# A change to a kernel

A Trainium2 kernel in raw Bass. Each change is traced through the code before it is run; then its result is given, and at the end why.

## The inputs

The reference program's inputs, by name, type and shape:

~~~text
x: float32 [2, 1024, 256]
ctx_1024: float32 [2, 77, 256]
mask_BxSxS2_ik1: int32 [2, 1024, 77]
L0_attn_Wq: float32 [256, 256]
L0_attn_Wk: float32 [256, 256]
L0_attn_Wv: float32 [256, 256]
L0_attn_rel_table: float32 [511, 16]
L0_attn_gamma: float32 [256]
L0_attn_beta: float32 [256]
L0_xattn_Wq: float32 [16, 256, 16]
L0_xattn_Wk: float32 [16, 256, 16]
L0_xattn_Wv: float32 [16, 256, 16]
L0_xattn_Wu: float32 [256, 256]
L0_xattn_bu: float32 [256]
L0_ffn_W1: float32 [8, 256, 1024]
L0_ffn_b1: float32 [8, 1024]
L0_ffn_W2: float32 [8, 1024, 256]
L0_ffn_b2: float32 [8, 256]
L0_ffn_gate_W: float32 [256, 8]
L0_ffn_shared_W: float32 [256, 256]
L0_ffn_shared_b: float32 [256]
L0_ffn_gamma: float32 [256]
L0_ffn_beta: float32 [256]
~~~

## The kernel

This version passes the check below. Parts that the changes do not touch are left out, as marked.

~~~python
from contextlib import ExitStack
import numpy as np
import concourse.bass as bass
from concourse import mybir
F32 = mybir.dt.float32
BF16 = mybir.dt.bfloat16
I32 = mybir.dt.int32
U32 = mybir.dt.uint32
ALU = mybir.AluOpType
ACT = mybir.ActivationFunctionType
AX = mybir.AxisListType
P = 128
B, S, D, H = 2, 1024, 256, 16
DH = D // H
NT = B * S // P
CP = S // P
KC = D // P
HG = 4
NG = H // HG
# ... lines 20 to 26 left out
CTX = 77
# ... lines 28 to 39 left out
CHUNK = 4
# ... lines 41 to 46 left out
def decoder_layer(nc, x, ctx_in, mask, wq, wk, wv, rel_rows, attn_g, attn_b, xwq, xwk, xwv, xwu, xbu,
# ... lines 48 to 53 left out
    with scope:
# ... lines 55 to 59 left out
        x_sb = sb("x_sb", [P, NT, D])
        xh_tag = sb("xh_tag", [P, NT, DX])
        xh = xh_tag[:, :, 0:D]
# ... lines 63 to 65 left out
        rstd = sb("rstd", [P, NT])
        shift = sb("shift", [P, NT])
# ... lines 68 to 72 left out
        before = sb("before", [P, P], BF16)
# ... lines 74 to 82 left out
        sizes = sb("sizes", [P, KC, 2, 4])[:, :, :, :]
        size = sb("size", [P, KC, 2])[:, :, :]
        size_prod = sb("size_prod", [P, KC])[:, :]
        head_bound = sb("head_bound", [1, H])[:, :]
# ... lines 87 to 96 left out
        head_rows = sb("head_rows", [P, 8])[:, :]
        counts = sb("counts", [CTX + 1, 2])[:, :]
        hide_max = sb("hide_max", [P, NT])
        k2_size = sb("k2_size", [P, KC])
# ... lines 101 to 107 left out
        class Region:
            def __init__(self, at):
                self.at = at // 4
            def take(self, shape, dt=F32):
# ... lines 112 to 117 left out
                sizes = dict(zip(names, shape[1:]))
# ... lines 119 to 168 left out
        q2_t = [None, r.take([P, KC, S])]
# ... lines 170 to 177 left out
        q2_t[0] = r.take([P, KC, S])
        x2_t = r.take([P, KC, 512])
# ... lines 180 to 209 left out
        ps = scope.enter_context(nc.psum_tensor("ps", [P, 8, 512], F32))
        x_in = [sem(f"x_in{b}") for b in range(B)]
        w_in, rel_in, table_fill, table_in = sem("w_in"), sem("rel_in"), sem("table_fill"), sem("table_in")
        ln_var, ln_std, dve_link = sem("ln_var"), sem("ln_std"), sem("dve_link")
# ... lines 214 to 223 left out
        half_in, o_half, o_out, o_tr, bias_read, dve_att = sem("half_in"), sem("o_half"), sem("o_out"), sem("o_tr"), sem("bias_read"), sem("dve_att")
# ... lines 225 to 233 left out
        x2_ps, x2_ready, q2_ps, q2_ready = sem("x2_ps"), sem("x2_ready"), sem("q2_ps"), sem("q2_ready")
        ctx_ps, ctx_ready, kv2_ps, kv2_ready = sem("ctx_ps"), sem("ctx_ready"), sem("kv2_ps"), sem("kv2_ready")
        hide_ready, hide_ps, hide_out = sem("hide_ready"), sem("hide_ps"), sem("hide_out")
        s2_ready, s2_free, pv2_done, o2_out = sem("s2_ready"), sem("s2_free"), sem("pv2_done"), sem("o2_out")
# ... lines 238 to 240 left out
        o2_ps, o2t_ready, u_ps, x2_added = sem("o2_ps"), sem("o2t_ready"), sem("u_ps"), sem("x2_added")
        w1_in, w2_in, sgw_in = sem("w1_in"), sem("w2_in"), sem("sgw_in")
        x3_ps, x3_ready, sg_ps, sg_read, sg_act, halved = (sem(n) for n in (
# ... lines 244 to 254 left out
        second_shift, second_ready = sem("second_shift"), sem("second_ready")
# ... lines 256 to 261 left out
        PB = 6
# ... lines 263 to 276 left out
        def needed(on, eng, which):
            eng.wait_ge(flag_set, which + 1)
# ... lines 279 to 282 left out
        def _(sp):
            def load_x(b):
                rows = x[b].rearrange("(a c o) f -> o a c f", c=CP, o=2)
                for o in range(2):
                    sp.dma_start(x_sb[64 * (1 - o):64 * (2 - o), CP * b:CP * (b + 1), :], rows[o]).then_inc(x_in[b], 16)
# ... lines 288 to 295 left out
            sp.dma_start(head_rows, consts["head_rows"]).then_inc(w_in, 16)
# ... lines 297 to 315 left out
            for b in range(B):
                sp.dma_start(shift_dram[b].rearrange("c h (a s) -> (c h) a s", a=2),
                             zeros[0:3 * H, :].bitcast(BF16).unsqueeze(1).to_broadcast([3 * H, 2, 512])).then_inc(zero_out, 16)
# ... lines 319 to 390 left out
            for b in range(B):
                with needed(nc.sync, sp, 1 + b):
                    sp.wait_ge(max2_split[b], 1)
                    for c in range(3):
                        at = CTX + 1 + H * c
                        sp.dma_start(hide_t[at:at + H, S * b:S * (b + 1)], neg_parts2[:, c, :]).then_inc(shift2_out[b], 16)
# ... lines 397 to 468 left out
        def _(pool):
# ... lines 470 to 477 left out
            for buf in range(2):
                nc.gpsimd.memset(v_grp[buf][:, :, :, DH:DH + 1], 1.0)
                nc.gpsimd.memset(v_grp[buf][:, :, :, DH + 1:32], 0.0).then_inc(pool_link, 1)
# ... lines 481 to 491 left out
            for b in range(B):
                for g in range(NG):
# ... lines 494 to 496 left out
                    nc.gpsimd.tensor_copy(v_grp[n % 2][:, :, :, 0:DH], values_of(b, g)).then_inc(vg_ready, 1)
# ... lines 498 to 518 left out
            for b in range(B):
                pool.wait_ge(*((xh_ready, NT + CP), (second_ready, CP))[b])
                shift_batch(b, xbu_sb).then_inc(x_shifted, 1)
            pool.wait_ge(xs_zero, 16 * 9)
            for ch in range(NT // CHUNK):
# ... lines 524 to 529 left out
                pool.wait_ge(sg_read, CHUNK * (ch + 1))
# ... lines 531 to 557 left out
        def _(act):
# ... lines 559 to 564 left out
            def natural(b):
                act.wait_ge(xt_ready[b], CP // 2)
                for k in range(KC):
                    for o in range(2):
                        src = xt_tile[:, k, S * b + 64 * (1 - o):S * b + 64 * (1 - o) + 1]
                        dst = xt_nat[:, k, S * b + o:S * b + o + 1]
                        nc.scalar.copy(dims(dst, [2, CP], [16, 64]), dims(src, [P, CP], [1, 64])).then_inc(nat_ready, 1)
# ... lines 572 to 579 left out
            def first_part(q):
# ... lines 581 to 583 left out
                nc.scalar.copy(parts[:, q % 4, 0, :], ps[:, qk_at[q] % PB, :]).then_inc(part0, 1)
            def second_part(q):
                act.wait_ge(rest1, q + 1)
                nc.scalar.copy(parts[:, q % 4, 1, :], rest[:, q % 4, :]).then_inc(part1, 1)
# ... lines 588 to 600 left out
            for stage in range(B * NG * NKT):
                for h in range(HG):
# ... lines 603 to 608 left out
                    nc.scalar.activation(probs_of(stage, h), ps[:, 2 * (u % 2):2 * (u % 2) + 2, :].rearrange("p a n -> p (a n)"),
                                         ACT.Exp, scale=float(D) ** -0.5).then_inc(s_free, 1)
            def turned_outputs(ch):
                for k in range(KC):
                    act.wait_ge(o2_ps, KC * ch + k + 1)
                    nc.scalar.copy(o2_t[:, k, :], ps[:, 6 + k, :]).then_inc(o2t_ready, 1)
            def turned_rows3(ch):
                for p in range(2):
                    act.wait_ge(x3_ps, 2 * ch + p + 1)
                    nc.scalar.copy(x3_t[:, :, 256 * p:256 * (p + 1)],
                                   ps[:, 6 + p, :].rearrange("p (k n) -> p k n", k=KC)).then_inc(x3_ready, 1)
            def shared_results(ch):
# ... lines 621 to 624 left out
                for t in range(CHUNK):
                    act.wait_ge(sg_ps, CHUNK * ch + t + 1)
                    nc.scalar.copy(logits[:, t, :], ps[:, 6 + t % 2, D:D + EXPERTS]).then_inc(gate_read, 1)
                    nc.scalar.copy(acc[:, CHUNK * ch + t, :], ps[:, 6 + t % 2, 0:D]).then_inc(sg_read, 1)
            def pair_weights(ch):
# ... lines 630 to 637 stand in the diff
                for hg in range(NG):
                    for pr in range(2):
                        u = 8 * ch + 2 * hg + pr
                        act.wait_ge(s2_ready, u + 1)
                        if pr == 0 and NG * ch + hg >= 2:
# ... lines 643 to 669 stand in the diff
            shared_results(3)
            pair_weights(3)
# ... lines 672 to 674 left out
            def turned_rows(j, buf, n):
                act.wait_ge(xs_ps, n)
                nc.scalar.copy(xs_t[:, buf, :, :], ps[:, 7, 0:KC * P].rearrange("p (k n) -> p k n", k=KC)).then_inc(xs_ready, 1)
# ... lines 678 to 689 left out
            with act.Fori(0, SURE) as i:
# ... lines 691 to 701 left out
        def _(dve):
            links = [0]
            def link(ins):
                links[0] += 1
                ins.then_inc(dve_link, 1)
                dve.wait_ge(dve_link, links[0])
# ... lines 708 to 717 left out
            def normalise(src, dst, b, eps):
# ... lines 719 to 729 left out
                for t in range(CP * b, CP * (b + 1)):
                    last = nc.vector.tensor_scalar(dst[:, t, :], src[:, t, :], mv[:, t, 0:1], rstd[:, t:t + 1],
                                                   ALU.subtract, ALU.mult)
                    last.then_inc(xh_ready, 1)
            for b in range(B):
                dve.wait_ge(x_in[b], 32)
                normalise(x_sb, xh, b, 1e-5)
# ... lines 737 to 750 left out
            def largest(q):
                kind, m, n = proj[qk_at[q]]
                nc.vector.tensor_reduce(sizes[:, m, "qk".index(kind), n:n + 1], parts[:, q % 4, 0, :], AX.X, ALU.max, apply_absolute_value=True)
            for q in range(len(qk_at)):
                first_rest(q)
                largest(q)
# ... lines 757 to 772 stand in the diff
                    n[0] += 1
                    ins.then_inc(s, 1)
                    dve.wait_ge(s, n[0])
                return linked
            def negated_parts(rows, banks, into, linked, done):
                linked(nc.vector.tensor_scalar(rows, ps[0:H, 4:4 + banks, :].rearrange("p a n -> p (a n)"), -1.0, None, ALU.mult))
                linked(nc.vector.tensor_copy(into[:, 0, :], rows))
                linked(nc.vector.tensor_tensor(rows, rows, into[:, 0, :], ALU.subtract))
                linked(nc.vector.tensor_copy(into[:, 1, :], rows))
                nc.vector.tensor_tensor(into[:, 2, :], rows, into[:, 1, :], ALU.subtract).then_inc(done, 1)
            with needed(nc.vector, dve, 0):
                dve.sem_inc(max_read, 2)
                with dve.Fori(0, NG) as g:
                    for b in range(B):
                        for h in range(HG):
                            for t in range(CP):
                                u = CP * (HG * b + h) + t
                                dve.wait_ge(max_ps, B * HG * CP * g + (u + 1))
                                nc.vector.tensor_reduce(row_max[:, CP * b + t, bass.ds(HG * g + h, 1)],
                                                        ps[:, 2 * (u % 2):2 * (u % 2) + 2, :].rearrange("p a n -> p (a n)"),
                                                        AX.X, ALU.max).then_inc(max_read, 1)
# ... lines 794 to 798 left out
            dve.sem_inc(o_half, 1)
            dve.sem_inc(o_out, 1)
# ... lines 801 to 810 stand in the diff
                n = NG * b + g
                dve.wait_ge(o_tr, n + 1)
                nc.vector.reciprocal(rden[:, :, :], turned[:, :, :, DH]).then_inc(dve_att, 1)
                dve.wait_ge(dve_att, 2 * n + 2)
                nc.vector.tensor_tensor(o_n[:, :, :, :], turned[:, :, :, 0:DH],
                                        rden[:, :, :].unsqueeze(3).to_broadcast([P, CP, HG, DH]), ALU.mult).then_inc(dve_att, 1)
                dve.wait_ge(dve_att, 2 * n + 3)
                nc.vector.tensor_tensor(heads_of(b, g), heads_of(b, g), o_n[:, :, :, :], ALU.add).then_inc(att_done, 1)
# ... lines 819 to 821 left out
            nc.vector.tensor_reduce(ctx_t[:, :, :, CTX:CTX + 1], ctx_t[:, :, :, 0:CTX], AX.X, ALU.add).then_inc(ctx_ready, 1)
            dve.wait_ge(work_zero, 1)
            nc.vector.tensor_copy(v2_sb[:, :, :, DH], counts[:, 0:1].unsqueeze(2).to_broadcast([CTX + 1, B, H]))
            dve.wait_ge(kv2_ps, 1)
            nc.vector.tensor_reduce(k2_size[:, :], ps[:, 6, 0:KC * B * CTX].rearrange("p (m n) -> p m n", m=KC),
                                    AX.X, ALU.max, apply_absolute_value=True)
            for m in range(KC):
                for j in range(H // KC):
                    last = nc.vector.tensor_scalar(k2_pad[:, :, H // KC * m + j, 0:CTX],
                                                   ps[:, 6, B * CTX * m:B * CTX * (m + 1)].rearrange("p (b t) -> p b t", b=B),
                                                   head_rows[:, j:j + 1], None, ALU.mult)
            last.then_inc(kv2_ready, 1)
            link(nc.vector.tensor_scalar(hide[:, :, 0:CTX], mask_sb, 0.0, NEG, ALU.is_equal, ALU.mult))
            link(nc.vector.tensor_reduce(hide_max[:, :], hide[:, :, 0:CTX], AX.X, ALU.max))
            nc.vector.tensor_scalar(hide[:, :, CTX], hide_max[:, :], -1.0, NEG, ALU.mult, ALU.add).then_inc(hide_ready, 1)
            dve.wait_ge(kv2_ps, 2)
            nc.vector.tensor_copy(v2_sb[:, :, :, 0:DH], ps[0:CTX + 1, 6, :].rearrange("p (b h d) -> p b h d", b=B, h=H))\
                .then_inc(kv2_ready, 1)
            for g in range(NG):
# ... lines 841 to 849 left out
                outputs_out(0, g)
                dve.wait_ge(bias_tr, g + 1)
                for b in range(B):
                    if nv:
                        nc.vector.tensor_copy(heads_of(b, g)[:, 0:nv],
                                              ps[:, 6, 0:P * nv].rearrange("p (c h b d) -> p c h b d", c=nv, h=HG, b=B)[:, :, :, b, :])
                    const = ps[:, 7, 0:P].rearrange("p (h b d) -> p h b d", h=HG, b=B)[:, :, b, :]
# ... lines 857 to 863 stand in the diff
                    ins.then_inc(dve_pair, 1)
                    dve.wait_ge(dve_pair, PAIR_LINKS * g + n[0])
# ... lines 866 to 879 left out
                moments(xh, 1e-3)
                for j in range(2):
                    last = nc.vector.scalar_tensor_tensor(out=tile(xh, j), in0=tile(xh, j), scalar=pair_mv[:, j, 0:1],
                                                          in1=attn_g_sb, op0=ALU.subtract, op1=ALU.mult)
                link_pair(last)
                for j in range(2):
                    last = nc.vector.scalar_tensor_tensor(out=tile(x_sb, j), in0=tile(xh, j), scalar=pair_r[:, j:j + 1],
                                                          in1=tile(x_sb, j), op0=ALU.mult, op1=ALU.add)
                link_pair(last)
                moments(x_sb, 1e-5)
                for j in range(2):
                    nc.vector.tensor_scalar(pair_rows[:, j, :], tile(x_sb, j), pair_mv[:, j, 0:1], pair_r[:, j:j + 1],
                                            ALU.subtract, ALU.mult).then_inc(xh_ready, 1)
                assert n[0] == PAIR_LINKS
                dve.wait_ge(x2_ps, g + 1)
                nc.vector.tensor_copy(x2_t[:, :, 0:256], ps[:, 6, :].rearrange("p (k n) -> p k n", k=KC)).then_inc(x2_ready, 1)
                dve.wait_ge(q2_ps, g + 1)
# ... lines 897 to 908 stand in the diff
                        dve.wait_ge(max2_ps[b], t + 1)
                        ins = nc.vector.tensor_tensor(hidden_s.rearrange("p (g h) t -> p g h t", g=NG),
                                                      ps[:, 0:NG, 0:HG * CTX].rearrange("p g (h t) -> p g h t", h=HG),
                                                      hide[:, CP * b + t, 0:CTX].unsqueeze(1).unsqueeze(1).to_broadcast([P, NG, HG, CTX]),
                                                      ALU.add)
                        linked(ins)
                        dve.sem_inc(max2_read[b], 1)
                        linked(nc.vector.tensor_reduce(row_max2[:, t, :], hidden_s, AX.X, ALU.max))
                    nc.vector.tensor_scalar(row_max2, row_max2, -float(2 ** 90), None, ALU.max).then_inc(max2_done[b], 1)
                    dve.wait_ge(max2_tr[b], 1)
                    negated_parts(neg_max2, 2, neg_parts2, linked, max2_split[b])
# ... lines 920 to 927 left out
            def second_root(eps):
                inverse_root(rstd[:, CP:NT], mv[:, CP:NT, 1], eps, CP, link)
            def second_scaled():
                for t in second:
                    last = nc.vector.scalar_tensor_tensor(out=xh[:, t, :], in0=xh[:, t, :], scalar=mv[:, t, 0:1],
                                                          in1=attn_g_sb, op0=ALU.subtract, op1=ALU.mult)
                link(last)
            def second_added():
                for t in second:
                    last = nc.vector.scalar_tensor_tensor(out=x_sb[:, t, :], in0=xh[:, t, :], scalar=rstd[:, t:t + 1],
                                                          in1=x_sb[:, t, :], op0=ALU.mult, op1=ALU.add)
                link(last)
# ... lines 940 to 948 stand in the diff
                dve.wait_ge(pv2_done, n + 1)
                nc.vector.tensor_copy(o2_tr[:, n % 2, :], ps[:, 4, :]).then_inc(o2_out, 1)
            def divide(n):
                hg = n % NG
                dve.wait_ge(o2_tr_done, n + 1)
                turned2 = ps[:, 5, :].rearrange("p (t h e) -> p t h e", t=CHUNK, h=HG)
                link(nc.vector.reciprocal(rden2, turned2[:, :, :, DH]))
                nc.vector.tensor_tensor(o2[:, :, 64 * hg:64 * (hg + 1)].rearrange("p t (h d) -> p t h d", h=HG),
                                        turned2[:, :, :, 0:DH],
                                        rden2.unsqueeze(3).to_broadcast([P, CHUNK, HG, DH]), ALU.mult).then_inc(o2_div, 1)
            def add_cross(ch):
                dve.wait_ge(x_shifted, 2 + ch // 2)
                for p in range(2):
                    dve.wait_ge(u_ps, 2 * ch + p + 1)
                    xs = x_sb[:, CHUNK * ch + 2 * p:CHUNK * ch + 2 * p + 2, :]
                    nc.vector.tensor_tensor(xs, ps[:, 6 + p, :].rearrange("p (t f) -> p t f", t=2), xs, ALU.add).then_inc(x2_added, 1)
            def moments3(ch):
                dve.wait_ge(x2_added, 2 * ch + 2)
                tiles = range(CHUNK * ch, CHUNK * (ch + 1))
                for t in tiles:
                    last = nc.vector.bn_stats(stats[:, t, :], x_sb[:, t, :])
# ... lines 970 to 973 left out
            def root3(ch):
                rows = slice(CHUNK * ch, CHUNK * (ch + 1))
                inverse_root(rstd[:, rows], mv[:, rows, 1], 1e-5, CHUNK, link)
# ... lines 977 to 987 left out
            def first_largest(values, top, best, picked):
# ... lines 989 to 991 left out
                link(nc.vector.tensor_reduce(best, cand, AX.X, ALU.max))
# ... lines 993 to 1001 left out
            def place(ch):
                dve.wait_ge(rank_ps, ch + 1)
                link(nc.vector.tensor_tensor(pos, ps[:, 7, 0:CHUNK * EXPERTS].rearrange("p (t e) -> p t e", e=EXPERTS),
                                             region.unsqueeze(1).to_broadcast(e_names), ALU.add))
                dve.sem_inc(rank_read, 1)
                rows = slice(CHUNK * ch, CHUNK * (ch + 1))
                for k in range(2):
                    link(nc.vector.tensor_tensor(hit, picks[:, k, rows, :], pos, ALU.mult))
                    link(nc.vector.tensor_reduce(place_f[:, k, rows], hit, AX.X, ALU.add))
                dve.wait_ge(pair_ready, ch + 1)
                link(nc.vector.tensor_scalar(over_one, over[:, rows], 1.0, None, ALU.add))
                link(nc.vector.reciprocal(weight, over_one))
                link(nc.vector.tensor_tensor(xh_tag[:, rows, D + 3], over[:, rows], weight, ALU.mult))
                link(nc.vector.tensor_tensor(xh_tag[:, rows, D + 2], weight, xh_tag[:, rows, D + 3], ALU.subtract))
                nc.vector.tensor_copy(slot[:, :, rows], place_f[:, :, rows]).then_inc(slot_ready, 1)
                if ch == NT // CHUNK - 1:
                    return
                link(nc.vector.tensor_reduce(both_n, both.rearrange("p t e -> p e t"), AX.X, ALU.add))
# ... lines 1020 to 1033 stand in the diff
                    second_root(1e-3)
                    leave(n)
# ... lines 1036 to 1039 left out
                    second_moments(x_sb)
# ... lines 1041 to 1043 left out
                    second_normalised()
                    divide(n + 2)
                else:
                    if ch != 2:
                        divide(n - 1)
                    if ch >= 2:
                        place(ch - 2)
                    add_cross(ch - 1)
                    moments3(ch - 1)
                    leave(n)
                    root3(ch - 1)
                    divide(n)
                    normalise3(ch - 1)
                    leave(n + 1)
                    divide(n + 1)
# ... lines 1059 to 1064 stand in the diff
            add_cross(3)
            moments3(3)
# ... lines 1067 to 1069 left out
            place(3)
            dve.wait_ge(count_ps, 1)
            link(nc.vector.tensor_tensor(full, thresholds, ps[:, 6, 0:EXPERTS].unsqueeze(2).to_broadcast([P, EXPERTS, NT]), ALU.is_lt))
            link(nc.vector.tensor_reduce(tiles_of, full, AX.X, ALU.add))
            link(nc.vector.tensor_tensor(full[:, :, 0:EXPERTS], tri, tiles_of.unsqueeze(1).to_broadcast([P, EXPERTS, EXPERTS]),
                                         ALU.mult))
            link(nc.vector.tensor_reduce(base, full[:, :, 0:EXPERTS], AX.X, ALU.add))
# ... lines 1077 to 1079 left out
            nc.vector.tensor_reduce(ended_n, ended, AX.X, ALU.add)
            link(nc.vector.tensor_tensor(ended_x, ended, tiles_of.unsqueeze(1).to_broadcast(by_tile), ALU.mult))
            link(nc.vector.tensor_reduce(ended_w, ended_x, AX.X, ALU.add))
# ... lines 1083 to 1085 left out
            link(nc.vector.tensor_scalar(expert_rank, expert_rank, float(EXPERTS), None, ALU.add))
# ... lines 1087 to 1090 left out
            link(nc.vector.tensor_reduce(last_f, run_f, AX.X, ALU.add))
# ... lines 1092 to 1164 left out
            def finish(n):
# ... lines 1166 to 1169 left out
                nc.vector.tensor_tensor(x_sb[:, rows, :], x_sb[:, rows, :], y_in[:, rows, :], ALU.add).then_inc(out_ready, 1)
            for n, (first, end) in enumerate(ROUNDS):
# ... lines 1172 to 1180 left out
                r = rstd[:, first:end]
# ... lines 1182 to 1184 left out
                nc.vector.scalar_tensor_tensor(out=shift[:, rows], in0=mv[:, rows, 0], scalar=-1.0, in1=r, op0=ALU.mult, op1=ALU.mult)\
                    .then_inc(out_moments, 1)
                if n >= 1:
                    finish(n - 1)
            finish(len(ROUNDS) - 1)
# ... lines 1190 to 1199 stand in the diff
                pe.wait_ge(xh_ready, 2 * pair + 2)
                if pair >= 2:
                    b, n = divmod(pair - 2, CP // 2)
                    pe.wait_ge(xt_ready[b], n + 1)
                for k in range(KC):
                    for j in range(2):
                        last = nc.tensor.transpose(ps[:, 6 + pair % 2, 256 * k + P * j:256 * k + P * (j + 1)],
                                                   xh[:, 2 * pair + j, P * k:P * (k + 1)], ident[:, :])
                last.then_inc(xt_ps, 1)
            def project(c):
# ... lines 1210 to 1221 left out
                bank = ps[:, c % PB, :]
                if kind == "v":
                    for j in range(2):
                        t = S * m + P * (2 * n + j)
                        for k in range(KC):
                            last = nc.tensor.matmul(bank[:, D * j:D * (j + 1)], xt_nat[:, k, t:t + P], wv_sb[:, k, :],
                                                    start=(k == 0), stop=(k == KC - 1))
                else:
                    w, src = (wq_sb, xt_tile) if kind == "q" else (wk_sb, xt_nat)
                    for k in range(KC):
                        last = nc.tensor.matmul(bank, w[:, k, P * m:P * (m + 1)], src[:, k, 512 * n:512 * (n + 1)],
# ... lines 1233 to 1237 left out
                project(c)
            for pair in range(CP // 2, NT // 2):
# ... lines 1240 to 1246 stand in the diff
            def turn_maxima(maxima, tiles, into):
                for t in range(tiles):
                    last = nc.tensor.transpose(ps[0:H, 4 + t // 4, P * (t % 4):P * (t % 4 + 1)], maxima[:, t, :], ident[:, :])
                last.then_inc(into, 1)
            with needed(nc.tensor, pe, 0):
                with pe.Fori(0, NG) as g:
# ... lines 1253 to 1264 left out
            def context(part):
# ... lines 1266 to 1291 left out
                if part in (3, 4):
                    if part == 4:
                        pe.wait_ge(hide_out, 1)
                    bank = ps[0:CTX + 1, 6, :].bitcast(BF16)
# ... lines 1296 to 1313 left out
            def values(stage, part):
# ... lines 1315 to 1320 left out
                if kt == 0 and at == 0:
                    pe.wait_ge((o_half, o_out)[half], n + 1)
# ... lines 1323 to 1331 left out
            def attention(b, g, buf):
# ... lines 1333 to 1344 left out
                def bias(jt):
# ... lines 1346 to 1360 left out
                def beside(st, half):
                    if st == 1 and half == 0 and 1 <= n <= NG:
                        turn_bias(n - 1)
                    if st == 2 and n > 0:
                        if half == 0 and n <= NG:
                            pe.wait_ge(bias_read, n)
                        if half == 0 and b == 1:
                            pe.wait_ge(q2_ready, g + 1)
# ... lines 1369 to 1373 left out
                    if b == 1 and (st, half) == (6, 1):
# ... lines 1375 to 1380 left out
                        last.then_inc(x2_ps, 1)
                    if b == 1 and st == 7:
                        if half == 0:
                            pe.wait_ge(x2_ready, g + 1)
                        for k in range(KC):
                            last = nc.tensor.matmul(ps[:, 7, 256 * half:256 * (half + 1)], xwq_sb[:, k, P * half:P * (half + 1)],
                                                    x2_t[:, k, 0:256], start=(k == 0), stop=(k == KC - 1))
                        if half == 1:
                            last.then_inc(q2_ps, 1)
# ... lines 1390 to 1400 left out
            pe.sem_inc(q2_ready, 1)
            for b in range(B):
                for g in range(NG):
                    attention(b, g, g % 2)
# ... lines 1405 to 1410 stand in the diff
            def scores2(ch, hg, pr):
                b, i = divmod(ch, 2)
                u = 8 * ch + 2 * hg + pr
# ... lines 1414 to 1416 left out
                for hh in range(2):
                    h = HG * hg + 2 * pr + hh
                    bank = ps[0:CTX + 1, 2 * (u % 2) + hh, :]
                    nc.tensor.matmul(bank, k2_pad[:, b, h, :], q2_t[b][:, h // 8, at], start=True, stop=False)
                    last = nc.tensor.matmul(bank, pick[:, h, :], hide_t[0:CTX + 1 + 3 * H, 512 * ch:512 * (ch + 1)],
                                            start=False, stop=True)
                last.then_inc(s2_ready, 1)
            def values2(n):
                ch, hg = divmod(n, NG)
                if n >= 1:
                    pe.wait_ge(o2_out, n)
                pe.wait_ge(s2_free, 2 * n + 2)
                for h in range(HG):
                    last = nc.tensor.matmul(ps[32 * h:32 * h + 32, 4, :], v2_sb[:, ch // 2, HG * hg + h, :],
                                            probs2[:, hg % 2, h, :], start=True, stop=True, tile_position=(0, 32 * h))
                last.then_inc(pv2_done, 1)
            def turn2(n):
                pe.wait_ge(o2_out, n + 1)
                if n >= 1:
                    pe.wait_ge(o2_div, n)
                for t in range(CHUNK):
                    last = nc.tensor.transpose(ps[:, 5, P * t:P * (t + 1)], o2_tr[:, n % 2, P * t:P * (t + 1)], ident[:, :])
                last.then_inc(o2_tr_done, 1)
# ... lines 1440 to 1446 stand in the diff
                    pe.wait_ge(rank_read, ch)
                for k in range(KC):
                    for t in range(CHUNK):
                        last = nc.tensor.transpose(ps[:, 6 + k, P * t:P * (t + 1)], o2[:, t, P * k:P * (k + 1)], ident[:, :])
                    last.then_inc(o2_ps, 1)
            def add_product(ch):
                pe.wait_ge(o2t_ready, KC * (ch + 1))
                for p in range(2):
                    for t in range(2):
                        for k in range(KC):
                            last = nc.tensor.matmul(ps[:, 6 + p, D * t:D * (t + 1)], o2_t[:, k, P * (2 * p + t):P * (2 * p + t + 1)],
                                                    xwu_sb[:, k, :], start=(k == 0), stop=(k == KC - 1))
                    last.then_inc(u_ps, 1)
            def turn_rows(first, bank_free, done):
                for p in range(2):
                    pe.wait_ge(*bank_free[p])
                    for k in range(KC):
                        for j in range(2):
                            last = nc.tensor.transpose(ps[:, 6 + p, 256 * k + P * j:256 * k + P * (j + 1)],
                                                       xh[:, first + 2 * p + j, P * k:P * (k + 1)], ident[:, :])
# ... lines 1467 to 1472 stand in the diff
                    if ch == 0:
                        pe.wait_ge(sgw_in, 32)
                    pe.wait_ge(x3_ready, 2 * (ch + 1))
                for t in range(2 * p, 2 * p + 2):
                    if p == 1:
                        pe.wait_ge(sg_read, CHUNK * ch + t - 1)
# ... lines 1479 to 1482 left out
            def ranks(ch):
                pe.wait_ge(both_ready, ch + 1)
                pe.wait_ge(seen_ready, ch + 1)
                pe.wait_ge(sg_read, CHUNK * (ch + 1))
                if ch == 0:
                    pe.wait_ge(q2_ready, NG + 2 * KC + 1)
                n = CHUNK * EXPERTS
                flat = both.rearrange("p t e -> p (t e)")
                nc.tensor.matmul(ps[:, 7, 0:n], before[:, :], flat, start=True, stop=False)
                for t in range(1, CHUNK):
                    nc.tensor.matmul(ps[:, 7, EXPERTS * t:n], ones[:, :], flat[:, 0:n - EXPERTS * t], start=False, stop=False)
                nc.tensor.matmul(ps[:, 7, 0:n], ones[:, :], seen_bf[:, :].unsqueeze(1).to_broadcast([P, CHUNK, EXPERTS]),
# ... lines 1495 to 1501 stand in the diff
                for m in range(KC):
                    for k in range(KC):
                        last = nc.tensor.matmul(ps[:, 6 + m, :], xwq_sb[:, k, P * m:P * (m + 1)], x2_t[:, k, :],
                                                start=(k == 0), stop=(k == KC - 1))
                    last.then_inc(q2_ps, 1)
# ... lines 1507 to 1517 stand in the diff
                            pe.wait_ge(o2_div, 2 * NG)
                        for t in range(CP):
                            if t >= 1:
                                pe.wait_ge(max2_read[b], t)
                            for hg in range(NG):
                                last = nc.tensor.matmul(ps[:, hg, 0:HG * CTX], q2_t[b][:, hg // 2, P * t:P * (t + 1)],
                                                        k2_pad[:, b, HG * hg:HG * (hg + 1), 0:CTX], start=True, stop=True)
# ... lines 1525 to 1529 left out
                if ch % 2 == 1:
                    turn2(n - 1)
# ... lines 1532 to 1546 stand in the diff
                if ch >= 1:
                    rows3(ch - 1)
                turn2(n + 1)
                scores2(ch, 3, 1)
                values2(n + 2)
                if ch >= 1:
                    shared_and_gate(ch - 1, 0)
# ... lines 1554 to 1564 stand in the diff
            add_product(3)
            rows3(3)
# ... lines 1567 to 1569 left out
            pe.wait_ge(sg_read, CHUNK * (NT // CHUNK))
# ... lines 1571 to 1574 left out
            def turn_tile(buf, n, ready=None):
                pe.wait_ge(xs_landed[buf], n)
                if ready is not None:
# ... lines 1578 to 1581 left out
            def layer1(j, buf, ready, summed=None):
                e = nc.tensor.value_load(tile_expert[0:1, bass.ds(j, 1)], min_val=0, max_val=EXPERTS - 1)
                pe.wait_ge(xs_ready, ready)
                if summed is not None:
# ... lines 1586 to 1677 left out
~~~

## The check

Each version is built for the chip and then run in the instruction-level simulator with its race detector on. The run must end, and the outputs must be finite and agree with the reference within bounds. A version can fail by a data race, a semaphore race, a deadlock, NaN or inf, wrong values, a read of memory that it has not written, or a refusal by the build. The simulator fills memory that was never written with NaN and refuses most reads of bytes that still belong to an earlier tile. The race detector takes semaphore waits and drains, with what follows from them, as order. Queue order serves between TensorE's matmuls and transposes, except in the row-tile case below; on another engine it does not order a compute instruction's write after an earlier compute instruction's read, whatever the distance. It also counts as data races, when nothing orders them, two engines on one PSUM bank and 32-partition quadrant, reads included; two matmuls from different row tiles of one tiling mode into one bank and quadrant; and two Pool instructions in which different Q7 cores both read or both write the same 16 partitions, the cores being counted from each operand's start partition. A wait on an engine's compute instruction covers its earlier compute instructions. Most reads of SBUF or PSUM bytes last written under another tensor's name are refused, padding included.

## Change 1, to the kernel above

~~~diff
--- before.py
+++ after.py
@@ -630,8 +630,24 @@
                 act.wait_ge(both_ready, ch + 1)
                 pair = over[:, CHUNK * ch:CHUNK * (ch + 1)]
                 nc.scalar.activation(pair, pair, ACT.Exp).then_inc(pair_ready, 1)
+            def second_rows(i):
+                act.wait_ge(second_shift, 1)
+                for t in range(CP + CHUNK * i, CP + CHUNK * (i + 1)):
+                    nc.scalar.activation(xh[:, t, :], x_sb[:, t, :], ACT.Identity, scale=rstd[:, t:t + 1],
+                                         bias=shift[:, t:t + 1]).then_inc(second_ready, 1)
+            def second_columns(i):
+                for p in range(2):
+                    act.wait_ge(x2_ps, NG + 2 * i + p + 1)
+                    nc.scalar.copy(x2_t[:, :, 256 * p:256 * (p + 1)],
+                                   ps[:, 6 + p, :].rearrange("p (k n) -> p k n", k=KC)).then_inc(x2_ready, 1)
+            def second_queries(i):
+                for m in range(KC):
+                    act.wait_ge(q2_ps, NG + KC * i + m + 1)
+                    nc.scalar.copy(q2_t[1][:, m, 512 * i:512 * (i + 1)], ps[:, 6 + m, :]).then_inc(q2_ready, 1)
             for ch in range(NT // CHUNK):
                 b, i = divmod(ch, 2)
+                if ch == 2:
+                    turned_outputs(1)
                 if i == 0:
                     with needed(nc.scalar, act, 1 + b):
                         act.wait_ge(shift2_out[b], 48)
@@ -643,27 +659,23 @@
                             act.wait_ge(pv2_done, NG * ch + hg - 1)
                         nc.scalar.activation(probs2[:, hg % 2, 2 * pr:2 * pr + 2, :], ps[0:CTX + 1, 2 * (u % 2):2 * (u % 2) + 2, :],
                                              ACT.Exp, scale=float(DH) ** -0.5).then_inc(s2_free, 1)
-                        if ch == 0 and (hg, pr) == (3, 0):
-                            act.wait_ge(second_shift, 1)
-                            for t in range(CP, NT):
-                                nc.scalar.activation(xh[:, t, :], x_sb[:, t, :], ACT.Identity, scale=rstd[:, t:t + 1],
-                                                     bias=shift[:, t:t + 1]).then_inc(second_ready, 1)
                         if ch >= 2 and (hg, pr) == (0, 0):
                             pair_weights(ch - 2)
-                        if ch >= 1 and (hg, pr) == (0, 1):
+                        if ch % 2 == 1 and (hg, pr) == (0, 1):
                             turned_outputs(ch - 1)
+                        if ch == 1 and (hg, pr) in ((0, 1), (2, 1)):
+                            second_rows(hg // 2)
+                        if ch == 1 and (hg, pr) == (1, 1):
+                            second_columns(0)
+                        if ch == 1 and (hg, pr) == (2, 0):
+                            second_queries(0)
                         if ch >= 1 and (hg, pr) == (3, 0):
                             turned_rows3(ch - 1)
                 if ch >= 1:
                     shared_results(ch - 1)
-                if b == 0:
-                    for p in range(2):
-                        act.wait_ge(x2_ps, NG + 2 * i + p + 1)
-                        nc.scalar.copy(x2_t[:, :, 256 * p:256 * (p + 1)],
-                                       ps[:, 6 + p, :].rearrange("p (k n) -> p k n", k=KC)).then_inc(x2_ready, 1)
-                    for m in range(KC):
-                        act.wait_ge(q2_ps, NG + KC * i + m + 1)
-                        nc.scalar.copy(q2_t[1][:, m, 512 * i:512 * (i + 1)], ps[:, 6 + m, :]).then_inc(q2_ready, 1)
+                if ch == 1:
+                    second_columns(1)
+                    second_queries(1)
             turned_outputs(3)
             pair_weights(2)
             turned_rows3(3)
@@ -757,16 +769,18 @@
                 if q >= 1:
                     third_part(q - 1)
             third_part(len(qk_at) - 1)
-            def bound(scale, which, linked):
+            def bound_sizes():
                 nc.vector.tensor_tensor(size_prod, size[:, :, 0], size[:, :, 1], ALU.mult).then_inc(bound_in, 1)
+            def bound_flag(scale, which, bank, linked):
                 dve.wait_ge(bound_ps, which + 1)
-                linked(nc.vector.tensor_copy(head_bound, ps[0:1, 7, 0:H]))
+                linked(nc.vector.tensor_copy(head_bound, ps[0:1, bank, 0:H]))
                 linked(nc.vector.tensor_reduce(most[:, 0:1], head_bound, AX.X, ALU.max))
                 nc.vector.tensor_scalar(flags[:, which:which + 1], most[:, 0:1], BOUND / scale, None, ALU.is_gt)\
                     .then_inc(flag_set, 1)
             dve.wait_ge(part2, len(qk_at))
             link(nc.vector.tensor_reduce(size, sizes, AX.X, ALU.max))
-            bound(float(D) ** -0.5, 0, link)
+            bound_sizes()
+            bound_flag(float(D) ** -0.5, 0, 7, link)
             def link_on(s):
                 n = [0]
                 def linked(ins):
@@ -801,10 +815,12 @@
             def heads_of(b, g):
                 return xh[:, CP * b:CP * (b + 1), bass.ds(64 * g, 64)].rearrange("p t (h d) -> p t h d", h=HG)
             turned = ps[:, 6:8, :].rearrange("p a (c h e) -> p (a c) h e", c=4, h=HG)
-            def outputs_out(b, g):
+            def outputs_out(b, g, between=None):
                 n = NG * b + g
                 dve.wait_ge(half_in, n + 1)
                 nc.vector.tensor_copy(o_t[:, 0:512], ps[:, 4, :]).then_inc(o_half, 1)
+                if between is not None:
+                    between()
                 dve.wait_ge(p_free, NKT * n + (NKT + 2))
                 nc.vector.tensor_copy(o_t[:, 512:1024], ps[:, 5, :]).then_inc(o_out, 1)
             def group_outputs(b, g):
@@ -857,7 +873,11 @@
                     last = nc.vector.tensor_copy(heads_of(b, g)[:, nv:CP], const.unsqueeze(1).to_broadcast([P, CP - nv, HG, DH]))
                 last.then_inc(bias_read, 1)
                 group_outputs(0, g)
-            with dve.Fori(0, NG) as g:
+            def cross_sizes(n):
+                link(nc.vector.tensor_reduce(size[:, :, 0], sizes[:, :, 0, 0:n], AX.X, ALU.max))
+                link(nc.vector.tensor_copy(size[:, :, 1], k2_size[:, :]))
+                bound_sizes()
+            def pair_rows_of(g):
                 n = [0]
                 def link_pair(ins):
                     n[0] += 1
@@ -897,12 +917,15 @@
                 pair_q = ps[:, 7, :].rearrange("p (m n) -> p m n", m=KC)
                 nc.vector.tensor_reduce(sizes[:, :, 0, bass.ds(g, 1)], pair_q, AX.X, ALU.max, apply_absolute_value=True)
                 nc.vector.tensor_copy(q2_t[0][:, :, bass.ds(256 * g, 256)], pair_q).then_inc(q2_ready, 1)
+            with dve.Fori(0, NG - 1) as g:
+                pair_rows_of(g)
                 outputs_out(1, g)
                 group_outputs(1, g)
-            def cross_bound(b, n):
-                link(nc.vector.tensor_reduce(size[:, :, 0], sizes[:, :, 0, 0:n], AX.X, ALU.max))
-                link(nc.vector.tensor_copy(size[:, :, 1], k2_size[:, :]))
-                bound(float(DH) ** -0.5, 1 + b, link)
+            pair_rows_of(NG - 1)
+            outputs_out(1, NG - 1, lambda: cross_sizes(NG))
+            bound_flag(float(DH) ** -0.5, 1, 4, link)
+            group_outputs(1, NG - 1)
+            def cross_maxima(b):
                 with needed(nc.vector, dve, 1 + b):
                     linked = link_on(dve_max2[b])
                     for t in range(CP):
@@ -940,9 +963,10 @@
             def second_normalised():
                 nc.vector.scalar_tensor_tensor(out=shift[:, CP:NT], in0=mv[:, CP:NT, 0], scalar=-1.0, in1=rstd[:, CP:NT],
                                                op0=ALU.mult, op1=ALU.mult).then_inc(second_shift, 1)
-            def second_sizes():
-                dve.wait_ge(q2_ready, NG + 2 * KC + 1)
-                link(nc.vector.tensor_reduce(sizes[:, :, 0, 0:1], q2_t[1], AX.X, ALU.max, apply_absolute_value=True))
+            def second_sizes(i):
+                dve.wait_ge(q2_ready, NG + KC * (i + 1) + 1)
+                link(nc.vector.tensor_reduce(sizes[:, :, 0, i:i + 1], q2_t[1][:, :, 512 * i:512 * (i + 1)], AX.X, ALU.max,
+                                             apply_absolute_value=True))
             def leave(n):
                 if n >= 2:
                     dve.wait_ge(o2_tr_done, n - 1)
@@ -1020,14 +1044,16 @@
                 link(nc.vector.tensor_tensor(seen[:, :], seen[:, :], both_n, ALU.add))
                 nc.vector.tensor_copy(seen_bf[:, :], seen[:, :]).then_inc(seen_ready, 1)
             dve.wait_ge(seen_ready, 1)
-            cross_bound(0, NG)
+            cross_maxima(0)
             for ch in range(NT // CHUNK):
                 b, i = divmod(ch, 2)
                 n = NG * ch
                 if ch == 2:
-                    second_sizes()
+                    second_sizes(1)
+                    cross_sizes(2)
                     divide(n - 1)
-                    cross_bound(1, 1)
+                    bound_flag(float(DH) ** -0.5, 2, 4, link)
+                    cross_maxima(1)
                 if ch == 0:
                     dve.wait_ge(att_done, B * NG)
                     second_moments(xh)
@@ -1059,6 +1085,8 @@
                     leave(n + 2)
                     choose(ch - 1)
                     divide(n + 2)
+                    if ch == 1:
+                        second_sizes(0)
                 leave(n + 3)
             divide(15)
             place(2)
@@ -1190,10 +1218,10 @@
         @block.tensor
         def _(pe):
             pe.wait_ge(w_in, 16 * 5)
-            def head_bounds(which):
+            def head_bounds(which, bank):
                 pe.wait_ge(bound_in, which + 1)
                 for m in range(KC):
-                    last = nc.tensor.matmul(ps[0:1, 7, 8 * m:8 * m + 8], size_prod[:, m:m + 1], head_rows,
+                    last = nc.tensor.matmul(ps[0:1, bank, 8 * m:8 * m + 8], size_prod[:, m:m + 1], head_rows,
                                             start=True, stop=True)
                 last.then_inc(bound_ps, 1)
             def turn_pair(pair):
@@ -1240,7 +1268,7 @@
                 turn_pair(pair)
             for c in range(2, len(proj)):
                 if c == len(proj) - 2:
-                    head_bounds(0)
+                    head_bounds(0, 7)
                 project(c)
             pe.wait_ge(rest1, len(qk_at))
             pe.wait_ge(v_ready, len(v_at))
@@ -1405,6 +1433,8 @@
             values(B * NG * NKT - 2, 3)
             for part in range(4):
                 values(B * NG * NKT - 1, part)
+            pe.wait_ge(o_half, B * NG + 1)
+            head_bounds(1, 4)
             pe.wait_ge(q2_ready, NG + 1)
             for half in range(2):
                 turn_group(B * NG, half)
@@ -1440,7 +1470,7 @@
             def outputs(ch):
                 pe.wait_ge(o2_div, NG * (ch + 1))
                 if ch < 2:
-                    pe.wait_ge(q2_ready, NG + KC * (ch + 1) + 1)
+                    pe.wait_ge(q2_ready, NG + 2 * KC * ch + 1)
                 else:
                     pe.wait_ge(sg_read, CHUNK * ch)
                 if ch >= 1:
@@ -1467,6 +1497,8 @@
                     last.then_inc(done, 1)
             def rows3(ch):
                 ready = (xh_ready, NT + CP + CHUNK * (ch + 1))
+                if ch == 0:
+                    pe.wait_ge(q2_ready, NG + KC + 1)
                 turn_rows(CHUNK * ch, (ready, ready), x3_ps)
             def shared_and_gate(ch, p):
                 if p == 0:
@@ -1495,7 +1527,7 @@
                                  start=False, stop=True).then_inc(rank_ps, 1)
             def second_columns(i):
                 pe.wait_ge(second_ready, CHUNK * (i + 1))
-                free = ((sg_read, CHUNK * i), (sg_read, CHUNK * i)) if i else ((q2_ready, NG + 1), (q2_ready, NG + 1))
+                free = ((sg_read, CHUNK * i), (sg_read, CHUNK * i)) if i else ((x2_added, 1), (x2_added, 2))
                 turn_rows(CP + CHUNK * i, free, x2_ps)
             def second_queries(i):
                 pe.wait_ge(x2_ready, NG + 2 * (i + 1))
@@ -1507,11 +1539,13 @@
             for ch in range(NT // CHUNK):
                 b, i = divmod(ch, 2)
                 n = NG * ch
+                if ch == 2:
+                    turn2(n - 1)
+                    outputs(1)
+                    pe.wait_ge(o2_out, n)
+                    head_bounds(2, 4)
+                    add_product(1)
                 if i == 0:
-                    if ch == 2:
-                        turn2(n - 1)
-                        pe.wait_ge(q2_ready, NG + 2 * KC + 1)
-                    head_bounds(1 + b)
                     with needed(nc.tensor, pe, 1 + b):
                         pe.wait_ge(dve_att, 2 * B * NG + 1)
                         if b == 1:
@@ -1532,15 +1566,19 @@
                 if ch >= 2:
                     ranks(ch - 2)
                 scores2(ch, 0, 1)
-                if ch >= 1:
+                if ch % 2 == 1:
                     outputs(ch - 1)
                 scores2(ch, 1, 0)
-                if ch >= 1:
+                if ch % 2 == 1:
                     add_product(ch - 1)
                 scores2(ch, 1, 1)
                 values2(n)
+                if ch == 1:
+                    second_columns(0)
                 scores2(ch, 2, 0)
                 turn2(n)
+                if ch == 1:
+                    second_queries(0)
                 scores2(ch, 2, 1)
                 values2(n + 1)
                 scores2(ch, 3, 0)
@@ -1554,11 +1592,11 @@
                 turn2(n + 2)
                 if ch >= 1:
                     shared_and_gate(ch - 1, 1)
-                if b == 0:
-                    second_columns(i)
+                if ch == 1:
+                    second_columns(1)
                 values2(n + 3)
-                if b == 0:
-                    second_queries(i)
+                if ch == 1:
+                    second_queries(1)
             turn2(NG * 4 - 1)
             ranks(2)
             outputs(3)
~~~

### Trace

1. Hunks in order.
- ACT helpers `second_rows`, `second_columns` and `second_queries`, and `turned_outputs(1)` at ch 2: they touch xh, x_sb, rstd, shift, x2_t, q2_t[1], o2_t and banks 6/7.
- ACT loop: the second-batch work moves from ch 0/1 into ch 1. `turned_outputs(ch - 1)` stays only for odd ch.
- DVE `bound` is split into `bound_sizes` and `bound_flag(.., bank, ..)`, on bank 7 or 4.
- `outputs_out` gets `between`.
- The pair Fori runs NG-1 trips. The last trip is peeled and carries bound 1.
- `second_sizes(i)` works on halves. Ch 2 gets `cross_sizes(2)`, divide, `bound_flag` and `cross_maxima(1)`.
- PE `head_bounds(which, bank)`: bound 0 on bank 7, bounds 1 and 2 on bank 4.
- PE `outputs` gets a new q2_ready count, `rows3(0)` a new q2_ready wait, and `second_columns(0)` new x2_added waits.
- PE loop: `outputs(1)` and `add_product(1)` move to the head of ch 2. second_columns/queries(0) move into the middle of ch 1.

2. Bound 1. Is bank 4 free for `head_bounds(1, 4)`?
- `dve.sem_inc(o_half, 1)` plus eight `outputs_out` calls gives 9. PE waits `B * NG + 1` = 9, which is the last bank 4 copy.
- `between` runs `cross_sizes(NG)` after that copy and raises bound_in to 2. `head_bounds(1, 4)` waits for 2.
- DVE then copies `o_t[:, 512:1024]` from bank 5, while PE writes bank 4.
- DVE waits bound_ps 2, reads `ps[0:1, 4, 0:H]`, and raises flag_set to 2.
- The next writers of bank 4 are the maxima turn and `values2(0)`, both after `needed(nc.tensor, pe, 1)`, which waits flag_set 2. The read is closed.

3. The peeled pair. `pair_rows_of(NG - 1)` with a Python integer gives `dve_pair` waits of PAIR_LINKS * 3 + n, and `bass.ds(256 * 3, 256)` = columns 768 to 1023 of S = 1024. The indices are in range, and q2_ready reaches NG + 1 = 5 with PE's own increment.

4. Ch 0. PE waits for no second-batch work now. ACT only exponentiates. DVE runs `second_normalised()`, so second_shift = 1, and ends with `leave(3)`, so o2_out = 4. Do the Pool counts survive? `shift_batch(1, ..)` waits second_ready 8, now reached at ACT ch 1 (2,1). The first `add_cross` needing batch 1 is `add_cross(2)` in ch 3, where x_shifted must be 3. Nothing waits too early.

5. Ch 1, n = 4, PE side.
- `turn2(3)`, then `outputs(0)`: o2_div 4, q2_ready NG + 0 + 1 = 5, no rank wait at ch 0.
- `add_product(0)` waits o2t_ready 2 from ACT (0,1).
- `values2(4)` waits s2_free 10 and o2_out 4; both arrive.
- `second_columns(0)` waits second_ready 4 (ACT (0,1), tiles 8 to 11) and x2_added 1 and 2. DVE reaches `add_cross(0)` after `divide(3)`, and its producer `add_product(0)` is already issued. Those reads free banks 6 and 7.

6. Ch 1 continued.
- ACT (1,1) copies both banks and x2_ready = 6. PE `second_queries(0)` waits NG + 2 = 6. Before it, `turn2(4)` needs o2_out 5, and `leave(4)` needs pv2_done 5, issued before.
- ACT (2,0) raises q2_ready to 7. `rows3(0)` waits NG + KC + 1 = 7, so banks 6/7 are free for it. Its xh_ready comes from `normalise3(0)`, past `divide(4)`.
- `shared_and_gate(0, ..)` then fills 6/7. `second_columns(1)` waits second_ready 8 and sg_read 4. `second_queries(1)` waits x2_ready 8. ACT reads them in the same order after `shared_results(0)`.
- DVE `second_sizes(0)` waits q2_ready 7, after `divide(6)`. No cycle here.

7. Does the later read in `second_rows` meet an overwritten x_sb, rstd or shift? `moments3(0)` and `root3(0)` write rows 0 to 3 of mv and rstd, while the read is of rows 8 to 15. The Pool shift of batch 1 waits second_ready 8, the last of those reads. `normalise3` is partly left out, but is given chunk 0. Nothing printed collides.

8. Ch 2, n = 8, PE head: `turn2(7)` waits o2_out 8 (`leave(7)`) and o2_div 7 (`divide(6)`), both reached. Then `outputs(1)`:
- `pe.wait_ge(o2_div, NG * (ch + 1))` = 8: DVE does `second_sizes(1)` (q2_ready 9, from ACT's end of ch 1), `cross_sizes(2)`, `divide(7)`. It arrives.
- `pe.wait_ge(q2_ready, NG + 2 * KC * ch + 1)` = 9: arrives.
- The hunk ends on the unchanged `if ch >= 1:` and the next printed line is `pe.wait_ge(rank_read, ch)`, so PE waits rank_read 1.

9. Who raises rank_read to 1? The printed increment is `dve.sem_inc(rank_read, 1)` inside `place(ch)`, after `dve.wait_ge(rank_ps, ch + 1)`. `place(0)` needs rank_ps 1. That comes from `ranks(0)`, issued by `if ch >= 2: ranks(ch - 2)`, which stands just before `scores2(ch, 0, 1)` of ch 2, behind the moved `outputs(1)` on PE's own queue. In the kernel above, `outputs(1)` came after `ranks(0)`, so the wait could be met.

10. Could an initial increment in the left-out lines satisfy it, as `max_read`, `o_half` and q2_ready have? In the old order `outputs(1)` wrote bank 7 after `ranks(0)` wrote it, and `place(0)` reads `ps[:, 7, 0:CHUNK * EXPERTS]`. Its other waits, o2_div 8 and q2_ready, are met before `place(0)` begins. Only rank_read 1 kept the write off that read. The Trainium skill's PSUM page counts a TensorE write beside a VectorE read of one bank and quadrant as a collision. A pre-increment would have made the passing version race, so the count starts at zero.

11. The DVE side also stops. After `divide(7)` it enters `bound_flag(.., 2, 4, link)` and waits bound_ps 3. `head_bounds(2, 4)` follows `outputs(1)` on PE. `place(0)` is further down, in the else branch of ch 2. ACT waits o2_ps in `turned_outputs(1)`. PE waits on DVE, DVE on PE, with no other source.

12. The rest, briefly: `head_bounds(2, 4)` after `pe.wait_ge(o2_out, n)` = 8 has bank 4 copied out. `add_product(1)` would find o2t_ready 4 from ACT's early `turned_outputs(1)`. For odd ch = 3, `outputs(2)` follows `ranks(1)`, so its wait of 2 is ordered properly. Only ch = 1 was moved ahead of its ranks call.

13. Weighing: steps 2 to 7 show no race in the moved accesses, and the blocked wait of step 8 is met on every schedule, at the start of ch 2. The forecast is that the run stops with PE at rank_read 1, DVE at bound_ps 3 and ACT at o2_ps.

Verdict before the run: it deadlocks (chance of passing: 4 in 100).

### Result

The version failed with a data race.

~~~text
RaceCondition: Single-core race (core 0)
READ(sizes) without proper synchronization with prior op WRITE(sizes) which is DVE instruction #368, but this READ is only synchronized with DVE instructions through #367.
Prior Instruction I-3802 : DVE TensorReduce wait:S[q2_ps]>=4 out=[dt.float32@sizes_set+3:[[16, 128], [8, 2]]] in=[dt.float32@ps_set+3584:[[4096, 128], [256, 2], [1, 256]]] op=AluOpType.max axis=AxisListType.X apply_absolute_value=True 
Current Instruction I-3806 : DVE TensorReduce out=[dt.float32@size_set:[[4, 128], [2, 2]]] in=[dt.float32@sizes_set:[[16, 128], [8, 2], [1, 4]]] op=AluOpType.max axis=AxisListType.X  update:S[dve_link]++1
~~~

## Trying a fix

The prior op writes `sizes` column 3 in `pair_rows_of(NG - 1)` (#368). The current op, the first of `cross_sizes(NG)`, reads columns 0 to 3, synchronised only through #367. The change moved it ahead of the `dve_att` waits of `group_outputs`; the `q2_t` and `o_t` copies between carry increments nobody on DVE awaits. The repair awaits the `o_half` copy: 1 + 8 = 9 = n + 2, only DVE's increments, covering #368. `second_sizes` already links.

Steps 8 to 11 name another fault, cured here too: `outputs(1)` must not await `rank_read` 1. Its banks are freed by `q2_ready` 9. But `ranks(0)` would then overwrite bank 7 before `add_cross(1)` reads it, so `ranks(0)` awaits `x2_added` 4 and `add_cross(1)` precedes `place(0)`.

~~~diff
--- before.py
+++ after.py
@@ -821,4 +821,5 @@
                 nc.vector.tensor_copy(o_t[:, 0:512], ps[:, 4, :]).then_inc(o_half, 1)
                 if between is not None:
+                    dve.wait_ge(o_half, n + 2)
                     between()
                 dve.wait_ge(p_free, NKT * n + (NKT + 2))
@@ -1073,7 +1074,10 @@
                     if ch != 2:
                         divide(n - 1)
+                    if ch == 2:
+                        add_cross(ch - 1)
                     if ch >= 2:
                         place(ch - 2)
-                    add_cross(ch - 1)
+                    if ch != 2:
+                        add_cross(ch - 1)
                     moments3(ch - 1)
                     leave(n)
@@ -1474,5 +1478,5 @@
                 else:
                     pe.wait_ge(sg_read, CHUNK * ch)
-                if ch >= 1:
+                if ch >= 2:
                     pe.wait_ge(rank_read, ch)
                 for k in range(KC):
@@ -1519,4 +1523,5 @@
                 if ch == 0:
                     pe.wait_ge(q2_ready, NG + 2 * KC + 1)
+                    pe.wait_ge(x2_added, 4)
                 n = CHUNK * EXPERTS
                 flat = both.rearrange("p t e -> p (t e)")
~~~

Nine increments of `o_half` need only DVE's own copies, so the first wait cannot block. `ranks(0)` waits for `add_cross(1)`, whose product PE issues at the head of chunk 2 and whose maxima PE supplies earlier, so no cycle closes. `place(0)` still precedes `normalise3(1)`, which guards the later use of bank 7. The risk left is in unprinted waits and reused memory around the moved second-batch work, never reached by the failed run. Chance of passing: 68 in 100.

The patched version passed the check.

The run confirms the four edits together, not on a chip and no hunk alone. They cure the race and, by the printed lines, the deadlock. "carry increments nobody on DVE awaits" is true only up to the read: `second_sizes` later waits on `q2_ready`. The `q2_ready` wait left in `ranks(0)` repeats that of `outputs(1)`. PE now waits for `add_cross(1)` before `ranks(0)`.

## Why change 1 failed

By the stated check, a DVE read of what DVE wrote needs a completion wait or a drain between them. `dve.wait_ge(dve_att, 2 * n + 2)` in `group_outputs` gave it before. The Trainium skill's VectorE page measured that one intervening DVE op removes the stale read, and two copies intervene here, so stale data on a chip is unlikely. For the deadlock: a wait moved ahead of what feeds it on its own queue never ends.

The trace in hindsight. Step 2 went wrong. It follows `between` for bank 4 and `bound_in`, and never asks who wrote the `sizes` that `cross_sizes(NG)` reads. Step 3 checks only the indices, the waits and `q2_ready` of the peeled trip. Listing the DVE instructions between the two reduces would have shown two copies and no wait on a DVE completion. Step 13's "no race in the moved accesses" is therefore false.

The deadlock of steps 8 to 11 holds by the printed lines, though the run did not show it: the race is met before the chunk loop. The patched version asks `rank_read` only from `ch >= 2`, and runs `add_cross(1)` before `place(0)`.

Step 12 also missed that `ranks(0)`, now behind `add_product(1)`, had no printed wait that covers DVE's read of the product in bank 7. The added `pe.wait_ge(x2_added, 4)` does. That hazard lay behind the deadlock.

To carry over. When a step on an engine other than TensorE is hoisted ahead of waits, list the last writer of each operand it reads and the last users of what it writes, on its own engine too. For each, find a drain or a wait that covers its completion, directly or through another engine that waited for it. Queue order between compute instructions and waits on other engines' earlier work do not supply it for this checker.
